# A change to a kernel

A Trainium2 kernel in raw Bass. Each change is traced through the code before it is run; then its result is given, and at the end why.

## The inputs

From the reference program:

~~~python
kernel_name = 'mk_flamingo_gated_d1_seqx_r4_e9f7d0'
~~~

The reference program's inputs, by name, type and shape:

~~~text
x: float32 [4, 512, 256]
ctx_1024: float32 [4, 512, 256]
mask_Bx1xSxS2_ik1: int32 [4, 1, 512, 512]
g_xattn: float32 [1]
g_ffn: float32 [1]
L0_xattn_adj: float32 [512, 512]
L0_xattn_Wq: float32 [256, 256]
L0_xattn_bq: float32 [256]
L0_xattn_Wk: float32 [256, 256]
L0_xattn_bk: float32 [256]
L0_xattn_Wv: float32 [256, 256]
L0_xattn_bv: float32 [256]
L0_xattn_Wo: float32 [256, 256]
L0_xattn_bo: float32 [256]
L0_ffn_gate_w: float32 [8, 256]
L0_ffn_w1: float32 [8, 256, 1024]
L0_ffn_b1: float32 [8, 1024]
L0_ffn_w2: float32 [8, 1024, 256]
L0_ffn_b2: float32 [8, 256]
~~~

## The kernel

This version passes the check below. Parts that the changes do not touch are left out, as marked.

~~~python
from contextlib import ExitStack
import concourse.bass as bass
from concourse import mybir
ALU = mybir.AluOpType
ACT = mybir.ActivationFunctionType
AX = mybir.AxisListType
F32 = mybir.dt.float32
BF16 = mybir.dt.bfloat16
I32 = mybir.dt.int32
ds = bass.ds
P = 128
EPS = 1e-5
SHUT = 1e28
BIG = 3e38
K_PARTS = (3, 3, 2)
PAIRS = sum(K_PARTS)
def build(nc, x, ctx_in, mask, g_xattn, g_ffn, adj, Wq, bq, Wk, bk, Wv, bv, Wo, bo,
          gate_w, w1, b1, w2, b2, out):
    B, S, E = x.shape
    X, _, DFF = w1.shape
    D = P // PAIRS
    H = E // D
    QT = S // P
    EC = E // P
    FC = DFF // P
    TOK = B * S
# ... lines 27 to 30 left out
    EARLY = -(-(KNOWN - X * (P - 1)) // P)
# ... lines 32 to 36 left out
    HG = 4
    ENTRY = 8
    NG = H // HG
    QH = 2
    GROUPS = QH * NG
    QPG = QT // QH
    TPG = QPG * HG
    TILES = GROUPS * TPG
    HALF = S // QH
    VW = 32
# ... lines 47 to 49 left out
    NB = 6
    NS = 3
    NTB = 2
# ... lines 53 to 62 left out
    def act_shifts(n, last=False):
        return sum(1 for i in range(n) if shift_on_act(i, last))
    def pool_shifts(n, last=False):
# ... lines 66 to 73 left out
    PRO = ["Wq", "Wk", "small", "next x", "next x", "next ctx", "next ctx", "next q", "next k", "next q", "next k",
           "Wv", "Wo", "gate"]
    PRE = len(PRO)
    FIRST_NEXT = PRO.index("next x")
    NEXT = 8
    TAIL_A = [(29, "out", 0), (33, "out", 1), (38, "normed", 0), (41, "normed", 1), (44, "gate", (0, 1)), (51, "rank", 0)]
# ... lines 80 to 107 stand in the diff
    FIRST_ABS_STEPS, FIRST_SHUT_STEPS = {1: 2, 4: 3}, {2: 2, 5: 3}
    MASK_STEPS, LATE_MASK_STEPS = {42: 0, 44: 1}, {13: 2, 15: 3}
# ... lines 110 to 112 left out
    LAST_SHIFT = len(LAST_USES) - PER
# ... lines 114 to 116 left out
    def ready(b, i):
        return b * PER + (PRE + i + 1)
# ... lines 119 to 124 left out
    with ExitStack() as st:
        def sb(name, shape, dt=F32):
            return st.enter_context(nc.sbuf_tensor(name, shape, dt))
# ... lines 128 to 138 left out
        vals = sb("vals", [P, QT, H, VW])
        o_sb = sb("o_sb", [P, NG, QH, HALF])
# ... lines 141 to 148 left out
        parts = sb("parts", [P, 2, 3, EC, S], BF16)
        rest = sb("rest", [P, S])
        wT = sb("wT", [P, 4, EC, E])
        minus_half = sb("minus_half", [P, QT])
        ident = sb("ident", [P, P])
        stats = sb("stats", [P, QT, 6])
        mv = sb("mv", [P, QT, 2])
        rstd = sb("rstd", [P, QT])
# ... lines 157 to 159 left out
        rowsp = early[0:2 * EC, 4 * E + P:5 * E].rearrange("c (g d h) -> c g d h", g=NQ, d=D)
# ... lines 161 to 168 left out
        bqc = colsm[:, X * FC:X * FC + EC]
        bkc = colsm[:, X * FC + EC:X * FC + 2 * EC]
# ... lines 171 to 179 stand in the diff
        hT = adjm[:].rearrange("p t s -> p (t s)").rearrange("p (u c t) -> p u c t", u=2, c=FC)
        xgT = xT[:].rearrange("p k (u t) -> p u k t", u=4)[:, 0:2]
# ... lines 182 to 186 left out
               xcin[:].rearrange("p w t e -> p (w t e)").rearrange("p (k f) -> p k f", k=EC), w1s[:, 3]]
        erow = [(spare[:, EC * DFF + 2 * E * u:EC * DFF + 2 * E * u + E],
# ... lines 189 to 194 stand in the diff
        ids = sb("ids", [P, B + 1, QT], I32)
        pair = sb("pair", [P, QT, ENTRY], I32)
# ... lines 197 to 205 left out
        ones = sb("ones", [P, P], BF16)
# ... lines 207 to 221 left out
        bank = [st.enter_context(nc.psum_tensor(f"bank{i}", [P, 512], F32)) for i in range(8)]
        sc_bank, tr_bank, pv_bank, sp_bank = bank[0:NS], bank[NS:NS + NTB], bank[5], bank[6:8]
# ... lines 224 to 233 left out
        (s_small, s_gatew, s_bcast, s_x, s_ctx, s_mask, s_const, s_m, s_stat, s_mv, s_rstd,
         s_xn, s_p0, s_rest, s_p1, s_parts, s_stack, s_adjm, s_penal, s_v, s_score,
         s_xT, s_masked, s_shact, s_shpool, s_trans, s_cact, s_abs, s_pv, s_osb, s_tg, s_vinit) = [
            sem(n) for n in (
                "small", "gatew", "bcast", "x", "ctx", "mask", "const", "m", "stat", "mv",
                "rstd", "xn", "p0", "rest", "p1", "parts", "stack", "adjm", "penal", "v",
# ... lines 240 to 243 left out
        s_adj, s_perm, s_issued = sem("adj"), sem("perm"), sem("issued")
        s_first = [sem(f"first{g}") for g in range(NG)]
# ... lines 246 to 254 stand in the diff
             "w2", "b2", "mx", "st", "wt")]
        r_slots = [sem("r_slots0"), sem("r_slots1")]
# ... lines 257 to 260 left out
        e_row, e_x1 = ([sem(f"e_{n}{u}") for u in range(EROWS)] for n in ("row", "x1"))
# ... lines 262 to 272 left out
        def early_y_bank(s):
            return (y_bank(0), y_bank(0), sp_bank[1][:, 0:E], y_bank(1), y_bank(0))[s]
        block = st.enter_context(nc.Block(no_gpsimd_drain=True))
        def wait_apart(eng, s, value):
# ... lines 277 to 283 stand in the diff
            return near * EC + m
        def stack_in(eng, par, t, g, m0, m1, ranks, done):
            pairs = [(q, k) for q, n in enumerate(K_PARTS) for k in range(n)]
            for rank in ranks:
                a = pairs[rank][t]
                eng.dma_start(
                    stack[rank:P:PAIRS, par, t, g * HG * EC:(g + 1) * HG * EC].rearrange(
                        "p o (h m) s -> p (o h) m s", m=EC)[:, :, m0:m1].rearrange("p h m s -> p h (m s)"),
                    parts[g * (P // NQ):(g + 1) * (P // NQ), t, a, m0:m1].rearrange("p m s -> p (m s)")).then_inc(done, 16)
        def heads_of(g):
            return g % NG if g < NG else HALF_ORDER[g % NG]
        def tile_of(n):
            g, r = divmod(n % TILES, TPG)
            qh, hg = g // NG, heads_of(g)
# ... lines 298 to 300 left out
        def _(sp):
# ... lines 302 to 316 left out
            for dst, src in ((bvb[:], bv), (bob[:], bo)):
                sp.dma_start(dst, src.rearrange("(o e) -> o e", o=1).to_broadcast([P, E])).then_inc(s_bcast, 16)
            for n, g in enumerate((g_xattn, g_ffn)):
                sp.dma_start(gr[:, n:n + 1], g.rearrange("(o e) -> o e", o=1).to_broadcast([P, 1])).then_inc(s_bcast, 16)
# ... lines 321 to 324 left out
            for m in range(EC):
                for g in range(NQ):
                    for t in range(2):
                        sp.wait_ge(s_parts, 2 * m + t + 1)
                        stack_in(sp, ds(0, 1), t, g, m, m + 1, range(FIRST_ACT[m * NQ + g] if t == 1 else 0, PAIRS),
                                 s_first[m * NQ + g])
                    if (m, g) == (0, 0):
                        sp.sem_inc(s_issued, 1)
            def load_xres(t, u):
                sp.dma_start(xres[:, u], xt_v[ds(t, 1)].rearrange("b p e -> p (b e)")).then_inc(t_x[u], 16)
            def rows_out(b, t, k):
                u = k % 2
                sp.wait_ge(t_row, b * 4 + k + 1)
                sp.dma_start(x1_d[ds((t + u) * P, P), :], rows[:, u, 0:E]).then_inc(t_out[u], 16)
                sp.dma_start(xn_d[ds((t + u) * P, P), :], rows[:, u, E:2 * E]).then_inc(t_out[u], 16)
            def compact(par, qh):
# ... lines 341 to 347 stand in the diff
                    sp.wait_ge(t_atT, b * 2)
                compact(par, 1)
            def compact_new(b, par):
                sp.wait_ge(s_osb, b * GROUPS + (NG + 1 + par))
                if par == 0:
                    sp.wait_ge(t_atT, b * 2 + 1)
                compact(par, 0)
            def next_xres(b, nxt, k):
                sp.wait_ge(t_x1, b * 4 + k + 1)
                if nxt is not None:
                    load_xres(nxt + k % 2, k % 2)
            def rows_free(b, k):
                for u in range(2):
                    sp.wait_ge(t_out[u], b * 64 + (16 * k + 32))
                    sp.wait_ge(t_x2T, b * 4 + k + u + 1)
                    sp.sem_inc(t_rowfree, 1)
# ... lines 364 to 377 left out
            for b in range(B - 1):
                t, par = b * QT, ds((b + 1) % 2, 1)
                if b == 0:
                    compact_old(0, 0)
# ... lines 382 to 387 stand in the diff
                for u in range(2):
                    next_xres(b, t, u)
                compact_new(b, 0)
                for u in range(2):
                    rows_out(b, (t + (NT - 2)) % NT, u)
                    sp.wait_ge(s_parts, (b + 1) * 4 + 3)
# ... lines 394 to 399 stand in the diff
                for u in range(2):
                    next_xres(b, t + 2, 2 + u)
                compact_old(b + 1, 0)
# ... lines 403 to 405 left out
            def load_w2(e):
# ... lines 407 to 412 stand in the diff
            for e in range(X // 2):
                load_w2(e)
            sp.wait_ge(s_adjm, B * QT)
            sp.dma_start(b2b, b2.rearrange("(o x) e -> o (x e)", o=1).to_broadcast([P, X * E]).rearrange(
                "p (x e) -> p x e", x=X)).then_inc(r_b2, 16)
            def early_w1(s):
                u = s % len(ew1)
                e = sp.value_load(eid[0:1, s:s + 1], min_val=0, max_val=X - 1)
# ... lines 421 to 426 stand in the diff
                early_w1(s)
            sp.wait_ge(r_scat, B * (16 * QT))
            for s in range(EARLY):
                at = sp.value_load(base_i[0:1, s:s + 1], min_val=0, max_val=X * TOK)
                sp.dma_start(slots[:, s], slot_d[ds(at, P), 0:2]).then_inc(e_slots, 16)
            sp.wait_ge(s_score, last * TILES + 6 * TILES // 8)
            for e in range(X // 2, X, 2):
# ... lines 434 to 440 stand in the diff
            for e in range(X // 2 + 1, X, 2):
                load_w2(e)
# ... lines 443 to 449 stand in the diff
            rows_out(B, NT - 2, 1)
            rows_free(B, 0)
            def load_slots(j, v, after=None):
                at = sp.value_load(base_i[0:1, ds(j + EARLY, 1)], min_val=0, max_val=X * TOK)
                if after is not None:
                    sp.wait_ge(f_xt, after + EARLY)
                sp.dma_start(slots[:, ds(j + EARLY, 1), :].rearrange("p s a -> p (s a)"),
                             slot_d[ds(at, P), 0:2]).then_inc(r_slots[v], 16)
# ... lines 458 to 478 left out
        def _(po):
            po.memset(ident[:], 0.0).then_inc(s_const, 1)
            po.memset(ones[:], 1.0).then_inc(s_const, 1)
# ... lines 482 to 484 left out
            po.affine_select(out=ident[:], in_=ident[:], compare_op=ALU.not_equal, fill=1.0, base=0,
                             pattern=[[-1, P]], channel_multiplier=1).then_inc(s_const, 1)
            po.memset(vals[:], 0.0).then_inc(s_vinit, 1)
            def norm(b):
                wait_apart(po, s_mv, b * QT + QT)
                po.tensor_scalar(mv[:, :, 1], mv[:, :, 1], EPS, None, ALU.add).then_inc(s_eps, 1)
                po.wait_ge(s_eps, b + 1)
                po.tensor_tensor(rstd[:], mv[:, :, 1], minus_half[:], ALU.pow).then_inc(s_rstd, 1)
# ... lines 493 to 499 stand in the diff
                    channel_multiplier=1).then_inc(s_const, 1)
# ... lines 501 to 518 left out
            po.memset(o_sb[:, :, 1, :], 1.0).then_inc(t_ones, 1)
            po.memset(logit[:], 0.0).then_inc(t_ones, 1)
# ... lines 521 to 528 left out
            def cast(b, i, t, m):
                wait_apart(po, s_md[i % 2], free(b, i) + 1)
                po.tensor_copy(parts[:, t, 1, m], rest[:]).then_inc(s_p1, 1)
            def split(t, m, nxt):
                po.wait_ge(s_p1, nxt * 4 + (2 * m + t + 1))
                po.tensor_tensor(parts[:, t, 2, m], rest[:], parts[:, t, 1, m], ALU.subtract).then_inc(s_parts, 1)
# ... lines 535 to 538 left out
            def tail_rstd(b, k):
                u = k % 2
                wait_apart(po, t_mv, b * 4 + k + 1)
                po.tensor_scalar(mv2[:, u, 1:2], mv2[:, u, 1:2], EPS, None, ALU.add).then_inc(t_eps, 1)
                po.wait_ge(t_eps, b * 4 + k + 1)
                po.tensor_tensor(rstd2[:, u:u + 1], mv2[:, u, 1:2], minus_half[:, 0:1],
                                 ALU.pow).then_inc(t_rstd, 1)
# ... lines 546 to 689 left out
        def _(pe):
            def bank_free(b, i):
                k = PRE + i
                if b > 0 or k >= 2:
                    pe.wait_ge(s_md[k % 2], free(b, i))
                return sp_bank[k % 2]
            pe.wait_ge(s_const, 3)
            def turn_w(w, i):
                pe.wait_ge(s_wraw[w], 16)
                o = bank_free(0, i)
                for k in range(EC):
                    for m in range(EC):
                        mm = pe.transpose(o[:, k * E + m * P:k * E + (m + 1) * P],
# ... lines 703 to 717 left out
            def turn_in(b, i, src, k):
                o = bank_free(b, i)
                for t in range(QT):
                    mm = pe.transpose(o[:, t * P:(t + 1) * P], src[:, t, k * P:(k + 1) * P], ident[:])
                mm.then_inc(s_m, 1)
            def project(b, i, w, src, m, k):
                o = bank_free(b, i) if k == 0 else sp_bank[i % 2]
                mm = pe.matmul(o[:], wT[:, w, k, m * P:(m + 1) * P], src[:, k],
# ... lines 726 to 750 left out
            def values(b, i, h):
                o = bank_free(b, i)
                for t in range(2):
                    for k in range(EC):
                        mm = pe.matmul(o[:, t * E:(t + 1) * E], cT[:, k, (2 * h + t) * P:(2 * h + t + 1) * P],
                                       wT[:, 2, k], start=k == 0, stop=k == EC - 1)
                mm.then_inc(s_m, 1)
            def tail_use(b, i, what, k):
                if what == "rank":
# ... lines 760 to 767 left out
                    for t in range(t0, t1 - 1):
                        for t2 in range(t + 1, t1):
                            mm = pe.matmul(o[:, t2 * X:(t2 + 1) * X], ones[:], onehot[:, t], start=False,
                                           stop=t == t1 - 2)
                    mm.then_inc(s_m, 1)
                    return
                if what == "gate":
                    pe.wait_ge(t_x2T, b * 4 + k[-1] + 1)
                    o = bank_free(b, i)
                    for j, kk in enumerate(k):
                        for c in range(EC):
                            mm = pe.matmul(o[:, j * X:(j + 1) * X], x2T[:, kk % 2, c], gateT[:, c],
                                           start=c == 0, stop=c == EC - 1)
# ... lines 781 to 788 stand in the diff
                if what == "normed":
                    pe.wait_ge(t_row, b * 4 + k + 1)
                    o = bank_free(b, i)
                    for c in range(EC):
                        mm = pe.transpose(o[:, c * P:(c + 1) * P], rows[:, u, E + c * P:E + (c + 1) * P],
                                          ident[:])
                mm.then_inc(s_m, 1)
            def scores(b, par, n):
# ... lines 797 to 803 left out
            def transposes(b, n):
# ... lines 805 to 811 left out
                for c in range(QT):
                    mm = pe.transpose(tr_bank[n % NTB][:, c * P:(c + 1) * P], prob[:, n % TILES % NB, c * P:(c + 1) * P],
                                      ident[:])
                mm.then_inc(s_trans, 1)
            def weigh(b, g, c):
                if c == 0:
                    pe.wait_ge(s_cact, b * TILES + TPG * (g + 1))
                    pe.wait_ge(s_osb, b * GROUPS + (g + 2))
                hg = heads_of(g)
                for j in range(HG):
                    mm = pe.matmul(pv_bank[32 * j:32 * j + 32, (g % 2) * HALF:(g % 2 + 1) * HALF],
                                   vals[:, c, hg * HG + j, :], pt[:, g % 2, c, j, :],
                                   start=c == 0, stop=c == QT - 1)
                if c == QT - 1:
                    mm.then_inc(s_pv, 1)
# ... lines 827 to 860 left out
            for n in range(LAG):
# ... lines 862 to 868 left out
                if n == GATE_STEP:
                    pe.wait_ge(s_gatew, 16)
                    o = bank_free(0, setup_at("gate"))
                    for k in range(EC):
                        mm = pe.transpose(o[:, k * X:(k + 1) * X], gate_r[:, k * P:(k + 1) * P], ident[0:X, 0:X])
                    mm.then_inc(s_m, 1)
# ... lines 875 to 877 left out
            def early_turn(s):
                pe.wait_ge(e_row[s % EROWS], 16 * (s // EROWS + 1))
                for k in range(EC):
                    mm = pe.transpose(xg_bank(s % 2)[:, k * P:(k + 1) * P],
                                      erow[s % EROWS][1][:, k * P:(k + 1) * P], ident[:])
                mm.then_inc(f_xt, 1)
            def early_hidden(s, half):
# ... lines 885 to 889 left out
                for c in range(half * FC // 2, (half + 1) * FC // 2):
                    for k in range(EC):
                        mm = pe.matmul(h_bank(u, c), ew1[w][:, k, c * P:(c + 1) * P], xgT[:, u, k],
                                       start=k == 0, stop=k == EC - 1)
                    mm.then_inc(f_h, 1)
# ... lines 895 to 898 left out
            def early_y(s, half):
                u = s % 2
                e = pe.value_load(eid[0:1, s:s + 1], min_val=0, max_val=X - 1)
                if half == 0:
                    pe.wait_ge(f_tmp, (1, 3, 3, 3, 4)[s])
                    if s in (2, 3):
                        pe.wait_ge(s_md[s % 2 ^ 1], tail_free(("gate", (0, 1)) if s == 2 else ("rank", 1)))
                    pe.wait_ge(r_w2, 16 * X)
                for c in range(half * FC // 2, (half + 1) * FC // 2):
                    pe.wait_ge(f_hT, s * FC + c + 1)
                    w = w2s[:, ds(e, 1), c, :].rearrange("p x e -> p (x e)")
                    mm = pe.matmul(early_y_bank(s), hT[:, u, c], w, start=c == 0, stop=c == FC - 1)
                if half == 1:
                    mm.then_inc(f_y, 1)
            def last_tail(what, k):
                tail_use(B, LAST_TAIL.index((what, k)) + LAST_SHIFT, what, k)
            for n in range(LAG, TILES + LT):
                step(B - 1, n, LAST_USES, True)
            pe.wait_ge(s_masked, B * TILES)
            for c in range(QT):
# ... lines 919 to 928 stand in the diff
            early_hidden(1, 1)
# ... lines 930 to 932 left out
            last_tail("normed", 0)
            last_tail("normed", 1)
            early_hidden(2, 0)
            last_tail("gate", (0, 1))
# ... lines 937 to 940 left out
            def turn_rows(i, v):
                pe.wait_ge(f_row[v], i * 16 + 16)
                for k in range(EC):
                    mm = pe.transpose(xg_bank((v + EARLY) % 2)[:, k * P:(k + 1) * P], rows[:, v, E + k * P:E + (k + 1) * P],
                                      ident[:])
                mm.then_inc(f_xt, 1)
# ... lines 947 to 956 left out
            def expert(j, i, v, last=False):
# ... lines 958 to 961 left out
                for c in range(FC):
                    for k in range(EC):
                        mm = pe.matmul(h_bank(u, c), w1s[:, v, k, c * P:(c + 1) * P], xgT[:, u, k],
                                       start=k == 0, stop=k == EC - 1)
                    mm.then_inc(f_h, 1)
# ... lines 967 to 969 left out
                for c in range(FC):
                    pe.wait_ge(f_hT, j * FC + (EARLY * FC + c + 1))
                    mm = pe.matmul(y_bank(u), hT[:, u, c],
                                   w2s[:, ds(e, 1), c, :].rearrange("p x e -> p (x e)"),
                                   start=c == 0, stop=c == FC - 1)
                mm.then_inc(f_y, 1)
# ... lines 976 to 983 left out
        def _(act):
            def turned_w(w, i):
                act.wait_ge(s_m, ready(0, i))
                act.activation(wT[:, w], sp_bank[i % 2][:].rearrange("p (k f) -> p k f", k=EC), ACT.Copy,
                               ).then_inc(s_md[i % 2], 1)
            def turned_heads(w, i):
                act.wait_ge(s_m, ready(0, i))
                act.activation(wT[:, w].rearrange("p k (g d h) -> p (k g) h d", g=E // (HG * D), d=D),
                               sp_bank[i % 2][:].rearrange("p (g h d) -> p g h d", h=HG, d=D), ACT.Copy,
                               scale=float(D) ** -0.5 if w == 0 else 1.0).then_inc(s_md[i % 2], 1)
            turned_heads(0, setup_at("Wq"))
            act.wait_ge(s_small, 48)
            act.activation(rowsp.rearrange("c g d h -> c g h d"), rowsq.rearrange("c (g h d) -> c g h d", h=HG, d=D),
                           ACT.Copy).then_inc(s_perm, 1)
            turned_heads(1, setup_at("Wk"))
            small = setup_at("small")
            act.wait_ge(s_m, ready(0, small))
            act.activation(colsm[:], sp_bank[small % 2][:, 0:X * FC + 2 * EC], ACT.Copy).then_inc(s_tg, 1)
            act.wait_ge(s_tg, 1)
            act.activation(bqc, bqc, ACT.Copy, scale=float(D) ** -0.5).then_inc(s_md[small % 2], 1)
            act.wait_ge(s_md[small % 2], free(0, small) + 1)
            def next_use(b, i, what, k, nxt):
                o = sp_bank[i % 2]
                act.wait_ge(s_m, ready(b, i))
                if what in ("next x", "next ctx"):
                    dst = xT if what == "next x" else cT
                    act.activation(dst[:, k], o[:], ACT.Copy).then_inc(s_xT, 1)
                    act.wait_ge(s_xT, nxt * 4 + (1 if what == "next x" else 3) + k)
                    act.sem_inc(s_md[i % 2], 1)
                else:
                    t = int(what == "next k")
                    if nxt == 1:
                        for g in range(NG):
                            act.wait_ge(s_first[g], FIRST)
                    if nxt > 1:
                        act.wait_ge(s_stack, (nxt - 1) * STACKED)
# ... lines 1020 to 1032 stand in the diff
            def take_abs(b, qt):
                if qt == 0:
                    act.wait_ge(s_mask, b * 16 + 16)
                act.activation(maski[:, qt].bitcast(F32), maski[:, qt], ACT.Abs).then_inc(s_abs, 1)
            def shut_out(b, qt):
                act.wait_ge(s_abs, b * QT + qt + 1)
                act.activation(maski[:, qt].bitcast(F32), maski[:, qt].bitcast(F32), ACT.Relu, scale=-SHUT,
                               bias=shut[:]).then_inc(s_penal, 1)
            def step(b, n, uses, last=False):
                c = n - LE
                if 0 <= c and (c < TILES or not last):
                    g, qt, q2, h, j = tile_of(c)
                    act.wait_ge(s_trans, b * TILES + c + 1)
                    if c >= 2 * TPG:
                        act.wait_ge(s_pv, b * GROUPS + (c // TPG - 1))
# ... lines 1048 to 1050 left out
                if n >= LO + TPG and (n - LO) % TPG == 0:
                    g = (n - LO) // TPG - 1
# ... lines 1053 to 1058 stand in the diff
                    take_abs(b + 1, ABS_STEPS[n])
                if n in SHUT_STEPS and not last:
# ... lines 1061 to 1078 left out
            for j, (n, what, k) in enumerate(NEXT_USES):
# ... lines 1080 to 1086 left out
                if (what, k) == ("next q", 1):
                    act.wait_ge(s_parts, 2)
                    stack_in(act, ds(0, 1), 1, 0, 0, 1, range(FIRST_ACT[0]), s_first[0])
            stack_in(act, ds(0, 1), 1, 1, 0, 1, range(FIRST_ACT[1]), s_first[1])
            for n in range(LAG):
# ... lines 1092 to 1100 left out
                if n == GATE_STEP:
                    gate = setup_at("gate")
                    act.wait_ge(s_m, ready(0, gate))
                    act.activation(gateT[:].rearrange("p k x -> p (k x)"), sp_bank[gate % 2][:, 0:EC * X],
                                   ACT.Copy).then_inc(s_md[gate % 2], 1)
# ... lines 1106 to 1110 left out
            def turned_rows(s, u):
                act.wait_ge(f_xt, s + 1)
                act.activation(xgT[:, u], xg_bank(u).rearrange("p (k q) -> p k q", k=EC),
                               ACT.Copy).then_inc(f_xgT, 1)
            def hidden(s, u, e, half):
                act.wait_ge(f_h, s * FC + (half + 1) * (FC // 2))
                for c in range(half * FC // 2, (half + 1) * FC // 2):
# ... lines 1118 to 1121 left out
            def last_tail(what, k):
                tail_use(B, LAST_TAIL.index((what, k)) + LAST_SHIFT, what, k)
            for n in range(LAG, TILES + LE):
# ... lines 1125 to 1130 stand in the diff
            route_exp(B, *RANKED[0])
            act.wait_ge(e_eid, 1)
            e = expert_of(0)
# ... lines 1134 to 1139 stand in the diff
            turned_rows(2, 0)
            last_tail("normed", 0)
            last_tail("normed", 1)
# ... lines 1143 to 1147 left out
            for s in range(3, EARLY):
                e = expert_of(s)
                for half in range(2):
# ... lines 1151 to 1168 left out
        def _(ve):
            def norm_stats(b, t):
# ... lines 1171 to 1173 left out
                ve.bn_aggr(mv[:, t], stats[:, t]).then_inc(s_mv, 1)
            def norm(b, t):
                ve.wait_ge(s_rstd, b + 1)
                ve.tensor_scalar(xin[:, t], xin[:, t], mv[:, t, 0:1], rstd[:, t:t + 1],
                                 ALU.subtract, ALU.mult).then_inc(s_xn, 1)
            def next_use(b, i, what, m, nxt):
# ... lines 1180 to 1184 left out
                if nxt > 0 or k > 1:
                    ve.wait_ge(s_parts, nxt * 4 + (k - 1))
                ve.scalar_tensor_tensor(out=rest[:], in0=sp_bank[i % 2][:], scalar=(bqc, bkc)[t][:, m:m + 1],
                                        in1=parts[:, t, 0, m], op0=ALU.add, op1=ALU.subtract
                                        ).then_inc(s_md[i % 2], 1)
            def values(b, i, h):
                ve.wait_ge(s_m, ready(b, i))
                for t in range(2):
                    ins = ve.tensor_tensor(vals[:, 2 * h + t, :, 0:D],
                                           sp_bank[i % 2][:, t * E:(t + 1) * E].rearrange("p (h d) -> p h d", d=D),
                                           bvb[:].rearrange("p (h d) -> p h d", d=D), ALU.add)
                    ins.then_inc((s_rest, s_v)[t], 1)
                ve.wait_ge(s_v, b * 2 + h + 1)
                ve.wait_ge(s_rest, b * 2 + h + 1)
# ... lines 1199 to 1204 stand in the diff
                    ve.wait_ge(s_m, ready(b, i))
                    ve.wait_ge(t_x[u], b * 32 + (8 * (k - u) + 16))
                    if b == 0 and k == 0:
                        ve.wait_ge(r_filled, 32)
                    ve.wait_ge(t_rowfree, b * 4 + k + 1)
                    ve.tensor_tensor(r[:, 0:E], o[:, 0:E], bob[:], ALU.add).then_inc(s_md[i % 2], 1)
                    ve.wait_ge(s_md[i % 2], free(b, i) + 1)
                    ve.scalar_tensor_tensor(out=r[:, 0:E], in0=r[:, 0:E], scalar=tg[:, 0:1], in1=xres[:, u],
                                            op0=ALU.mult, op1=ALU.add).then_inc(t_x1, 1)
                if what == "gate":
                    ve.wait_ge(s_m, ready(b, i))
                    t = (k[0] + 2) % 4
                    ve.tensor_copy(logit[:, t:t + len(k), :].rearrange("p t x -> p (t x)"),
                                   o[:, 0:len(k) * X]).then_inc(s_md[i % 2], 1)
                if what == "rank":
                    ve.wait_ge(s_m, ready(b, i))
                    if b < B:
                        place_tokens(b, i, o, b)
                    else:
                        if k == 1:
                            first = LAST_TAIL.index(("rank", 0)) + LAST_SHIFT
                            ve.wait_ge(s_md[first % 2], free(B, first) + 1)
                        place_tokens(b, i, o, b + k, *RANKED[k])
                        place_rest(b, b + k, *RANKED[k])
            def scale(b, half):
# ... lines 1230 to 1235 stand in the diff
                ve.wait_ge(t_x1, b * 4 + k + 1)
                ve.bn_stats(st2[:, u], rows[:, u, 0:E]).then_inc(t_stat, 1)
                wait_apart(ve, t_stat, b * 4 + k + 1)
                ve.bn_aggr(mv2[:, u], st2[:, u]).then_inc(t_mv, 1)
            def norm_row(b, k):
                u = k % 2
                r = rows[:, u]
                ve.wait_ge(t_rstd, b * 4 + k + 1)
                ve.tensor_scalar(r[:, E:2 * E], r[:, 0:E], mv2[:, u, 0:1], rstd2[:, u:u + 1],
                                 ALU.subtract, ALU.mult).then_inc(t_row, 1)
# ... lines 1246 to 1252 left out
            def link(ins, call):
                Links.k += 1
                ins.then_inc(r_dve, 1)
                ve.wait_ge(r_dve, call * ROUTE_LINKS + Links.k)
            def route_shift(b, gates, call, t0=0, t1=QT):
                for i in gates:
                    ve.wait_ge(s_md[i % 2], free(b, i) + 1)
# ... lines 1260 to 1337 left out
            def step(b, n, uses, last=False):
                if n < TILES or not last:
# ... lines 1340 to 1346 left out
                    ve.tensor_tensor_reduce(out=prob[:, m % NB], in0=sc_bank[m % NS][:], in1=adjm[:, qt],
                                            scale=-1.0, scalar=BIG, op0=ALU.add, op1=ALU.min,
                                            accum_out=negmax[:, m % NB:m % NB + 1]).then_inc(s_masked, 1)
                for i, what, k in at_step(uses, n - VE_AT):
                    if what == "values":
                        values(b, i, k)
                    elif not what.startswith("next"):
                        tail_use(b, i, what, k)
                for i, what, k in at_step(uses, n - VE_QK_AT):
                    next_use(b, i, what, k, b + 1)
# ... lines 1357 to 1362 stand in the diff
                    norm_row(b, ROW_STEPS[last][n])
                if n == SHIFT_STEP[last]:
                    route_shift(b, [last_gate_i if last else gate_i], b)
                if n == PICK_STEPS[last][0]:
                    route_tops(b)
                if n == PICK_STEPS[last][1]:
                    route_first(b, b)
                if n == PICK_STEPS[last][2]:
# ... lines 1371 to 1418 left out
            ve.wait_ge(s_md[small % 2], free(0, small) + 1)
            for j, (n, what, m) in enumerate(NEXT_USES):
                i = first_next(j)
                next_use(0, i, what, m, 0)
                if what in ("next q", "next k"):
                    t = int(what == "next k")
                    ve.wait_ge(s_md[i % 2], free(0, i) + 1)
                    ve.tensor_copy(parts[:, t, 1, m], rest[:]).then_inc(s_p1, 1)
                    ve.wait_ge(s_p1, 2 * m + t + 1)
                    ve.tensor_tensor(parts[:, t, 2, m], rest[:], parts[:, t, 1, m], ALU.subtract
                                     ).then_inc(s_parts, 1)
# ... lines 1430 to 1438 left out
            ve.wait_ge(s_vinit, 2)
            ve.wait_ge(s_const, 19)
            ve.wait_ge(t_ones, 2)
            ve.wait_ge(r_fill, 32)
            ve.sem_inc(t_rowfree, 2)
            ve.sem_inc(r_free, 1)
            ve.sem_inc(s_osb, 2)
# ... lines 1446 to 1450 left out
            ve.sem_inc(f_tmp, 2)
            def expert_out(s, e, y, x, o, w):
                ve.tensor_tensor(o, y, b2b[:, ds(e, 1), :].rearrange("p x e -> p (x e)"), ALU.add).then_inc(f_tmp, 1)
                ve.wait_ge(f_tmp, s + 3)
                ve.scalar_tensor_tensor(out=o, in0=o, scalar=w, in1=x, op0=ALU.mult, op1=ALU.add).then_inc(f_out, 1)
# ... lines 1456 to 1463 left out
            def last_tail(what, k):
# ... lines 1465 to 1472 stand in the diff
            for k in range(2):
                norm_row(B, k)
            early_out(0)
            last_gate = last_tail("gate", (0, 1))
# ... lines 1477 to 1480 left out
            last_rank = last_tail("rank", 1)
            early_out(1)
            linked = (B + 2) * ROUTE_LINKS
            def then(ins):
                nonlocal linked
                linked += 1
                ins.then_inc(r_dve, 1)
                ve.wait_ge(r_dve, linked)
            ve.wait_ge(s_md[last_rank % 2], free(B, last_rank) + 1)
# ... lines 1490 to 1514 left out
            def expert(j):
# ... lines 1516 to 1519 left out
                ve.scalar_tensor_tensor(out=rows[:, v, 0:E], in0=b2b[:, ds(e, 1), :].rearrange("p x e -> p (x e)"),
                                        scalar=w, in1=rows[:, v, 0:E], op0=ALU.mult, op1=ALU.add).then_inc(f_tmp, 1)
# ... lines 1522 to 1550 left out
~~~

## The check

Each version is built for the chip and then run in the instruction-level simulator with its race detector on. The run must end, and the outputs must be finite and agree with the reference within bounds. A version can fail by a data race, a semaphore race, a deadlock, NaN or inf, wrong values, a read of memory that it has not written, or a refusal by the build. The simulator fills memory that was never written with NaN and refuses most reads of bytes that still belong to an earlier tile.

## Change 1, to the kernel above

~~~diff
--- before.py
+++ after.py
@@ -80,28 +80,28 @@
     USES = sorted([(10, "values", 0), (11, "values", 1)] + TAIL_A
                   + [(12, "next x", 0), (14, "next x", 1), (17, "next ctx", 0), (19, "next ctx", 1),
                      (20, "next q", 0), (26, "next k", 0), (30, "next q", 1), (35, "next k", 1)]
-                  + [(53, "out", 2), (56, "out", 3), (61, "normed", 2), (63, "gate", (2,)), (65, "normed", 3),
+                  + [(54, "out", 2), (57, "out", 3), (62, "normed", 2), (64, "gate", (2,)), (65, "normed", 3),
                      (68, "gate", (3,))], key=lambda use: use[0])
-    LAST_USES = sorted([(10, "values", 0), (11, "values", 1), (20, "out", 0), (22, "out", 1), (27, "normed", 0), (29, "normed", 1),
-                        (31, "gate", (0, 1)), (39, "rank", 0), (52, "out", 2), (55, "out", 3), (60, "normed", 2), (62, "gate", (2,)),
+    LAST_USES = sorted([(10, "values", 0), (11, "values", 1), (22, "out", 0), (24, "out", 1), (29, "normed", 0), (31, "normed", 1),
+                        (33, "gate", (0, 1)), (41, "rank", 0), (52, "out", 2), (55, "out", 3), (60, "normed", 2), (62, "gate", (2,)),
                         (65, "normed", 3), (67, "gate", (3,))], key=lambda use: use[0])
-    LAST_TAIL = [("rank", 0), ("out", 0), ("out", 1),
+    LAST_TAIL = [("heads", 0), ("heads", 1), ("rank", 0), ("turn", 0), ("turn", 1), ("out", 0), ("out", 1),
                  ("normed", 0), ("normed", 1), ("gate", (0, 1)), ("rank", 1)]
     RANKED = ((0, 2), (2, 4))
     FIRST_RANK = (68, 70, 71, 72)
     NEXT_USES = [(k, w, a) for k, w, a in USES if w.startswith("next")]
     ACT_AT, VE_AT, ACT_QK_AT, VE_QK_AT = 1, 1, 2, 3
     OUT_STATS_AT = VE_AT + 1
-    SCALE_STEPS = ((20, 50), (17, 50))
-    OUT_RSTD = ({32: 0, 36: 1, 56: 2, 59: 3}, {23: 0, 25: 1, 55: 2, 59: 3})
-    ROW_STEPS = ({36: 0, 39: 1, 59: 2, 63: 3}, {25: 0, 27: 1, 57: 2, 61: 3})
-    SHIFT_STEP, EXP_STEP, PICK_STEPS = (45, 33), (46, 34), ((47, 48, 49), (35, 36, 37))
+    SUMS_STEPS, SCALE_STEPS = ((14, 47), (14, 46)), ((20, 52), (20, 50))
+    OUT_RSTD = ({32: 0, 36: 1, 57: 2, 60: 3}, {25: 0, 27: 1, 55: 2, 59: 3})
+    ROW_STEPS = ({36: 0, 39: 1, 60: 2, 63: 3}, {27: 0, 29: 1, 57: 2, 61: 3})
+    SHIFT_STEP, EXP_STEP, PICK_STEPS = (45, 35), (46, 36), ((47, 48, 49), (37, 38, 39))
     STATS_STEPS, RSTD_STEP, NORM_STEPS = (61, 62, 64, 65), 67, (69, 70, 72, 73)
     CAST_STEPS = {n + VE_QK_AT + 1: (i, w, a) for i, (n, w, a) in enumerate(USES)
                   if w in ("next q", "next k")}
     SPLIT_STEPS = {n + 1: use for n, use in CAST_STEPS.items()}
-    SLOT_STEPS, SCATTERED_STEP = ((54, 59, 62, 67), (41, 43, 46, 47)), (73, 60)
-    TABLE_STEPS = (41, 42, 43, 44, 45, 48, 49, 50, 51, 52, 65, 66)
+    SLOT_STEPS, SCATTERED_STEP = ((54, 59, 62, 67), (43, 45, 48, 49)), (73, 60)
+    TABLE_STEPS = (43, 44, 45, 46, 47, 49, 50, 51, 52, 53, 65, 66)
     INDEX_STEP, NORMED_STEPS = TILES - 5, (TILES - 5, TILES - 2)
     ABS_STEPS = {29: 0, 34: 1, 40: 2, 45: 3}
     SHUT_STEPS = {31: 0, 36: 1, 44: 2, 48: 3}
@@ -171,9 +171,11 @@
         rows = sb("rows", [P, 2, 2 * E])
         xres = sb("xres", [P, 2, E])
         oc = sb("oc", [P, EC, HALF])
+        rc = rest[0:H, 0:HALF]
         rs = sb("rs", [P, EC, HALF])
         atT = sb("atT", [P, EC, HALF])
         x2T = sb("x2T", [P, 2, EC, P])
+        attn = oc
         zrow = atT[0:1, 0]
         gate_r = oc[0:X, 0]
         b2b = maski[:].rearrange("p t s -> p (t s)").bitcast(F32).rearrange("p (x e) -> p x e", x=X)
@@ -189,6 +191,7 @@
                  spare[:, EC * DFF + 2 * E * u + E:EC * DFF + 2 * E * (u + 1)]) for u in range(2)]
         erow.append((xT[:, 0, S - E:S], xT[:, 1, S - E:S]))
         erow += [(o_sb[:, 2 * u, 0, :], o_sb[:, 2 * u + 1, 0, :]) for u in range(2)]
+        rinv = sb("rinv", [P, 2, H])
         st2 = sb("st2", [P, 2, 6])
         mv2 = sb("mv2", [P, 2, 2])
         rstd2 = sb("rstd2", [P, 2])
@@ -246,9 +249,9 @@
         r_fill, r_filled = sem("r_fill"), sem("r_filled")
         s_eps, t_eps, s_half = sem("eps"), sem("t_eps"), sem("half")
         s_md = [sem("md0"), sem("md1")]
-        (t_comp, t_rinv, t_atT, t_x1, t_stat, t_mv, t_rstd, t_row, t_x2T, t_rowfree, r_dve, t_ones) = [
+        (t_comp, t_sums, t_over, t_rc, t_rinv, t_attn, t_atT, t_x1, t_stat, t_mv, t_rstd, t_row, t_x2T, t_rowfree, r_dve, t_ones) = [
             sem("t_" + n) for n in (
-                "comp", "rinv", "atT", "x1", "stat", "mv", "rstd", "row", "x2T", "rowfree", "r_dve", "ones")]
+                "comp", "sums", "over", "rc", "rinv", "attn", "atT", "x1", "stat", "mv", "rstd", "row", "x2T", "rowfree", "r_dve", "ones")]
         (r_exp, r_sub, r_oh, r_pair, r_scat, r_free, r_ids, r_init, r_eid, r_w2,
          r_b2, r_mx, r_st, r_wt) = [sem("r_" + n) for n in (
              "exp", "sub", "oh", "pair", "scat", "free", "ids", "init", "eid",
@@ -277,7 +280,8 @@
             eng.wait_ge(s, value)
             eng.sem_inc(s_waited[eng is nc.vector], 1)
         FIRST = 16 * 2 * PAIRS
-        COMPACT = 16 * 2 * 2 * HG
+        COMPACT = 16 * 2 * HG
+        SPREAD = 16 * NG
         STACKED = NQ * FIRST
         def place_of(h):
             m, near = divmod(h, H // EC)
@@ -341,7 +345,14 @@
                 for j in range(HG):
                     to = slice(par * P // 2 + j * D, par * P // 2 + (j + 1) * D)
                     sp.dma_start(oc[to], o_sb[j * VW:j * VW + D, par::2, qh]).then_inc(t_comp, 16)
-                    sp.dma_start(rs[to], o_sb[j * VW + D:(j + 1) * VW, par::2, qh]).then_inc(t_comp, 16)
+                if par == 1:
+                    sp.dma_start(rc, o_sb[D:P:VW, :, qh]).then_inc(t_sums, 16)
+            def spread(b, half):
+                sp.wait_ge(t_rc, b * 2 + (half + 1))
+                for a in range(NG):
+                    at = a % 2 * P // 2
+                    sp.dma_start(rs[at:at + P // 2, a // 2], rc[a:H:NG].rearrange("j (o q) -> j o q", o=1).to_broadcast(
+                        [HG, D, HALF])).then_inc(t_over, 16)
             def compact_old(b, par):
                 sp.wait_ge(s_osb, b * GROUPS + (2 if par == 1 or b == 0 else 0))
                 if par == 0 and b > 0:
@@ -382,6 +393,7 @@
                 compact_old(b, 1)
                 sp.wait_ge(s_adjm, b * QT + QT)
                 sp.dma_start(maski[:], m_v[ds(b + 1, 1)].rearrange("b p t e -> p (b t) e")).then_inc(s_mask, 16)
+                spread(b, 0)
                 if b + 2 < B:
                     load_x(b + 2)
                     load_ctx(b + 2)
@@ -394,6 +406,7 @@
                     stack_in(sp, par, 0, u, 0, EC, range(PAIRS), s_stack)
                 rows_free(b, 0)
                 compact_new(b, 1)
+                spread(b, 1)
                 sp.wait_ge(s_parts, (b + 1) * 4 + 4)
                 for g in range(NQ):
                     stack_in(sp, par, 1, g, 0, EC, range(PAIRS), s_stack)
@@ -407,6 +420,7 @@
                 sp.dma_start(w2s[:, e], w2[e].rearrange("(c p) f -> p c f", p=P)).then_inc(r_w2, 16)
             last = B - 1
             compact_old(last, 1)
+            spread(last, 0)
             tail_pair(last, last * QT - 2, 0, last * QT)
             compact_new(last, 0)
             sp.wait_ge(s_score, last * TILES)
@@ -421,6 +435,7 @@
                 sp.dma_start(ew1[u], w1_v[ds(e, 1)].rearrange("x p k f -> p (x k) f")).then_inc(e_w1[u], 16)
             sp.wait_ge(s_stack, last * STACKED)
             compact_new(last, 1)
+            spread(last, 1)
             sp.wait_ge(e_eid, 1)
             sp.wait_ge(s_xT, B * 4)
             for s in range(3):
@@ -434,7 +449,6 @@
                 load_w2(e)
             for k in range(2, 4):
                 next_xres(last, last * QT + 2, k)
-            compact_old(B, 0)
             for k in range(2, 4):
                 rows_out(last, last * QT, k)
             sp.wait_ge(s_score, B * TILES)
@@ -443,7 +457,6 @@
             rows_free(last, 2)
             sp.wait_ge(s_pv, B * GROUPS)
             early_w1(3)
-            compact_old(B, 1)
             sp.wait_ge(f_h, FC)
             early_w1(4)
             rows_out(B, NT - 2, 0)
@@ -493,7 +506,7 @@
             po.wait_ge(s_half, 2)
             norm(0)
             po.wait_ge(s_vinit, 1)
-            po.memset(vals[:, :, :, D:VW], 1.0).then_inc(s_vinit, 1)
+            po.memset(vals[:, :, :, D:D + 1], 1.0).then_inc(s_vinit, 1)
             po.affine_select(out=ltri[:], in_=ones[:], compare_op=ALU.is_gt, fill=0.0, base=0,
                              pattern=[[1, P]], channel_multiplier=-1).then_inc(s_const, 1)
             po.iota(ids[:].rearrange("p b t -> p (b t)"), pattern=[[P, (B + 1) * QT]], base=-S,
@@ -781,8 +794,18 @@
                     mm.then_inc(s_m, 1)
                     return
                 u = k % 2
+                if what == "heads":
+                    o = bank_free(b, i)
+                    for a in range(NG):
+                        mm = pe.transpose(o[:, a * P:(a + 1) * P], o_sb[:, a, 1, u * P:(u + 1) * P],
+                                          ident[:])
+                if what == "turn":
+                    pe.wait_ge(t_attn, k + 1)
+                    o = bank_free(b, i)
+                    for c in range(EC):
+                        mm = pe.transpose(o[:, c * P:(c + 1) * P], attn[:, u, c * P:(c + 1) * P], ident[:])
                 if what == "out":
-                    pe.wait_ge(t_atT, b * 2 + (k // 2 + 1))
+                    pe.wait_ge(t_atT, b * 2 + (k // 2 + 1 if b < B else k + 1))
                     o = bank_free(b, i)
                     for c in range(EC):
                         mm = pe.matmul(o[:, 0:E], atT[:, c, u * P:(u + 1) * P], wT[:, 3, c], start=c == 0, stop=c == EC - 1)
@@ -919,10 +942,15 @@
                 weigh(B - 1, GROUPS - 1, c)
             pe.wait_ge(e_eid, 1)
             early_turn(0)
+            pe.wait_ge(s_osb, B * GROUPS + 2)
+            last_tail("heads", 0)
+            last_tail("heads", 1)
             early_hidden(0, 0)
             early_turn(1)
             early_hidden(0, 1)
             last_tail("rank", 0)
+            last_tail("turn", 0)
+            last_tail("turn", 1)
             early_hidden(1, 0)
             last_tail("out", 0)
             last_tail("out", 1)
@@ -1020,13 +1048,18 @@
                     act.activation(parts[:, t, 0, k], o[:], ACT.Identity,
                                    bias=(bqc, bkc)[t][:, k:k + 1]).then_inc(s_p0, 1)
             def tail_use(b, i, what, k):
-                if what != "normed":
-                    return
-                act.wait_ge(s_m, ready(b, i))
-                act.activation(x2T[:, k % 2], sp_bank[i % 2][:, 0:E].rearrange("p (k q) -> p k q", k=EC),
-                               ACT.Copy).then_inc(t_x2T, 1)
-                act.wait_ge(t_x2T, b * 4 + k + 1)
-                act.sem_inc(s_md[i % 2], 1)
+                if what == "turn":
+                    act.wait_ge(s_m, ready(b, i))
+                    act.activation(atT[:, :, k * P:(k + 1) * P], sp_bank[i % 2][:, 0:E].rearrange("p (k q) -> p k q", k=EC),
+                                   ACT.Copy).then_inc(t_atT, 1)
+                    act.wait_ge(t_atT, b * 2 + (k + 1))
+                    act.sem_inc(s_md[i % 2], 1)
+                if what == "normed":
+                    act.wait_ge(s_m, ready(b, i))
+                    act.activation(x2T[:, k % 2], sp_bank[i % 2][:, 0:E].rearrange("p (k q) -> p k q", k=EC),
+                                   ACT.Copy).then_inc(t_x2T, 1)
+                    act.wait_ge(t_x2T, b * 4 + k + 1)
+                    act.sem_inc(s_md[i % 2], 1)
             def route_exp(call, t0=0, t1=QT):
                 act.wait_ge(r_sub, call + 1)
                 act.activation(logit[:, t0:t1], logit[:, t0:t1], ACT.Exp).then_inc(r_exp, 1)
@@ -1053,6 +1086,7 @@
                     act.wait_ge(s_pv, b * GROUPS + g + 1)
                     if b > 0 or g >= NG:
                         act.wait_ge(t_comp, COMPACT * (b * 2 + g // NG))
+                        act.wait_ge(t_sums, 16 * (b * 2 + g // NG))
                     act.activation(o_sb[:, heads_of(g), g // NG], pv_bank[:, (g % 2) * HALF:(g % 2 + 1) * HALF],
                                    ACT.Copy).then_inc(s_osb, 1)
                 if n in ABS_STEPS and not last:
@@ -1125,6 +1159,7 @@
                 step(B - 1, n, LAST_USES, True)
             act.wait_ge(s_pv, B * GROUPS)
             act.wait_ge(t_comp, COMPACT * (B * 2 - 1))
+            act.wait_ge(t_sums, 16 * (B * 2 - 1))
             act.activation(o_sb[:, heads_of(GROUPS - 1), (GROUPS - 1) // NG],
                            pv_bank[:, (GROUPS - 1) % 2 * HALF:((GROUPS - 1) % 2 + 1) * HALF], ACT.Copy).then_inc(s_osb, 1)
             turned_rows(0, 0)
@@ -1134,6 +1169,8 @@
             hidden(0, 0, e, 0)
             turned_rows(1, 1)
             hidden(0, 0, e, 1)
+            last_tail("turn", 0)
+            last_tail("turn", 1)
             e = expert_of(1)
             hidden(1, 1, e, 0)
             hidden(1, 1, e, 1)
@@ -1199,6 +1236,17 @@
                 ve.sem_inc(s_md[i % 2], 1)
             def tail_use(b, i, what, k):
                 o = sp_bank[i % 2]
+                if what == "heads":
+                    u = k % 2
+                    o4 = o[:].rearrange("p (h w) -> p h w", w=VW)
+                    ve.wait_ge(s_m, ready(b, i))
+                    ve.reciprocal(rinv[:, u], o4[:, :, D]).then_inc(t_rinv, 1)
+                    ve.wait_ge(t_rinv, k + 1)
+                    ve.tensor_tensor(attn[:, u].rearrange("p (h d) -> p h d", d=D), o4[:, :, 0:D],
+                                     rinv[:, u].rearrange("p (h o) -> p h o", o=1).to_broadcast([P, H, D]),
+                                     ALU.mult).then_inc(t_attn, 1)
+                    ve.wait_ge(t_attn, k + 1)
+                    ve.sem_inc(s_md[i % 2], 1)
                 if what == "out":
                     u = k % 2
                     r = rows[:, u]
@@ -1230,6 +1278,13 @@
                 ve.wait_ge(t_comp, COMPACT * (b * 2 + (half + 1)))
                 ve.reciprocal(rs[:], rs[:]).then_inc(t_rinv, 1)
                 ve.wait_ge(t_rinv, b * 2 + (half + 1))
+                ve.tensor_tensor(atT[:], oc[:], rs[:], ALU.mult).then_inc(t_atT, 1)
+            def invert(b, half):
+                ve.wait_ge(t_sums, 16 * (b * 2 + (half + 1)))
+                ve.reciprocal(rc, rc).then_inc(t_rc, 1)
+            def scale(b, half):
+                ve.wait_ge(t_comp, COMPACT * (b * 2 + (half + 1)))
+                ve.wait_ge(t_over, SPREAD * (b * 2 + (half + 1)))
                 ve.tensor_tensor(atT[:], oc[:], rs[:], ALU.mult).then_inc(t_atT, 1)
             def row_stats(b, k):
                 u = k % 2
@@ -1357,6 +1412,8 @@
                 for i, what, k in at_step(uses, n - OUT_STATS_AT):
                     if what == "out":
                         row_stats(b, k)
+                if n in SUMS_STEPS[last]:
+                    invert(b, SUMS_STEPS[last].index(n))
                 if n in SCALE_STEPS[last]:
                     scale(b, SCALE_STEPS[last].index(n))
                 if n in ROW_STEPS[last]:
@@ -1465,8 +1522,9 @@
                 tail_use(B, LAST_TAIL.index((what, k)) + LAST_SHIFT, what, k)
                 return LAST_TAIL.index((what, k)) + LAST_SHIFT
             ve.wait_ge(r_b2, 16)
+            last_tail("heads", 0)
+            last_tail("heads", 1)
             last_tail("rank", 0)
-            scale(B, 0)
             for k in range(2):
                 last_tail("out", k)
                 row_stats(B, k)
~~~

### Trace

1. Hunks, in order.
 - Schedules: `USES`, `LAST_USES`, `LAST_TAIL` (four new uses), and the step tables; `SUMS_STEPS` is new.
 - `rc = rest[0:H, 0:HALF]` and `attn = oc` are aliases; `rinv` is new, 128 bytes a partition.
 - Semaphores `t_sums`, `t_over`, `t_rc`, `t_attn` are added; `COMPACT` is halved; `SPREAD` is new.
 - SP: `compact` loads sums into `rc` once per half; `spread` broadcasts `rc` into `rs`; `compact_old(B, ...)` is removed.
 - Pool: ones go only in column D of `vals`.
 - PE, ACT, VE: "heads" and "turn" for the last half; ACT waits on `t_sums`; `invert` and a second `scale` are added.

2. Sizes. A bank of 512 holds `EC*E`, with E = EC·128, so E = 256 and EC = 2. D = 128//8 = 16, H = 16, NG = 4. `S` fills a bank: S = 512, QT = 4, HALF = 256, TPG = 8, TILES = 64, GROUPS = 8. SBUF growth is small.

3. Do the new DMAs have the right layout? `o_sb[D:P:VW, :, qh]` is partitions 16, 48, 80, 112 by 4 by 256; `rc` is 16 by 256, so row j·4+a. `rc[a:H:NG]` takes the four j of group a, repeated 16 times: 64 rows, into `rs[at:at + P // 2, a // 2]`. `oc` has head (a, j) at partition (a%2)·64+16j, index a//2. They match. `stack_in` also pairs differently split shapes of equal count. Closed.

4. Counts. `t_comp`: 2 parities × 4 j × 16 = 128 = `COMPACT`. `t_sums`: 16 per half. `t_over`: 4 × 16 = 64 = `SPREAD`. ACT's `16 * (b * 2 + g // NG)` for g < 4 needs the halves through new(b-1), and for g ≥ 4 also old(b). Correct. The next half's first compaction waits `t_atT`, which follows VE's waits on `t_sums` (through `t_rc`) and `t_over`, so increments of two halves do not mix.

5. Is the retained first `scale` harmful? The second `def scale` replaces it, so `t_rinv` is raised only by "heads", and `t_rinv, k + 1` is 1 then 2. Closed.

6. The last half. "heads" turns four 128-column blocks; column a·128+32j+w is head a·4+j, so `o4[:, :, D]` is the sum and the first 16 columns are values. `attn[:, u]` is 256 wide in natural feature order; "turn" puts feature c·128+p in `atT[:, c]`, the order of step 3. The multiply has one PSUM tensor input, which the Trainium skill's PSUM page allows. Every column of `o_sb` is written, since `vals` is zeroed first.

7. Does the tail deadlock or use a wrong bank? The PE order is heads 0, 1, rank 0, turn 0, 1, out 0, 1, as in `LAST_TAIL`. Bank reuse: rank 0 after heads 0 (VE), turn 0 after heads 1 (VE), turn 1 after rank 0 (VE), out 0 after turn 0 (ACT). Each use raises `s_md` once. Gate moves from index 5 to 9 and rank 1 from 6 to 10, same parity, so the bank tests in `early_y` keep their banks. `t_atT` reaches 2B+1 and 2B+2 for out 0 and out 1. ACT reaches "turn" after `hidden(0, 0, e, 1)`, whose matmuls PE issues earlier. Closed.

8. `rc` shares bytes with `rest`. Half 0: `rc` is inverted at VE step 14, and VE at step 20 waits `t_over`; the first write of `rest` by "next q" 0 is VE step 20+3 = 23. The earlier side is closed too: SP passed `s_parts` ≥ 4 in the setup loop, or `(b + 1) * 4 + 4` in the previous trip.

9. Half 1, for b < B-1. The write is in `compact_new(b, 1)`: `sp.dma_start(rc, o_sb[D:P:VW, :, qh])`. The last use of `rest` in the batch is "next k" 1 at 35: VE writes at 38, Pool `cast` reads at 39, Pool `split` reads at 40 and raises `s_parts` to (b+1)·4+4. SP has waited only `s_parts, (b + 1) * 4 + 3` before this DMA; `sp.wait_ge(s_parts, (b + 1) * 4 + 4)` comes after `spread(b, 1)`. Does another wait cover the split?

10. The `s_osb` wait. `b * GROUPS + (NG + 1 + par)` is 8b+6; with the initial 2 that is four groups. ACT copies group 3 at step LO+32. The step loop must contain both step 10 ("values") and step 73 (`SCATTERED_STEP`); 64 steps from LAG give LAG = 10. Group 7 is copied at LO+64, which must be at most 73, so LO ≤ 9 and group 3 comes by step 41.

11. What does ACT know of Pool by then? Through `s_trans` it knows the shift of tile 41-LE. Shift, transpose and ACT copy appear to be successive stages; if each is at least one step later, that Pool shift is at step 39 or earlier, before the split at 40. The exact lags are left out.

12. The `rows_free(b, 0)` wait. `t_x2T` ≥ 4b+2 comes from "normed" 1: PE step 41, ACT step 42. PE's `bank_free` there waits `s_md` of the use two earlier, which is "next k" 1. That proves VE's write of `rest` and not Pool's reads, since `cast` itself starts from that same `s_md`. By the argument of step 11 the shift behind ACT's step 42 is Pool step 40 at the latest, and it would have to stand after the split. `t_out` rests on `t_row` from VE step 39, and `t_rstd` from Pool step 36. None covers the split.

13. So on the printed waits, the DMA write of partitions 0-15, columns 0-255 of `rest` is unordered with `split(..)` reading `rest[:]`. The passing code never wrote `rest` by DMA. In the last batch there are no "next" uses, so only earlier batches are exposed.

14. Remaining. The `vals` change leaves zeros in columns 17-31, which nothing divides by. `erow` 3 and 4 overwrite `o_sb[..., 0, :]`; the wait guarding them is left out. The row steps keep their order: out 2 at 54, its stats 56, rstd 57, row 60, normed 62.

15. Weighing. Layout, counts, banks and the tail order hold. The weak place is `rc` inside `rest` in the second half: the wait that would order it stands after the DMA, and the other waits seem to reach no later than Pool step 40. Pool's lags are unseen, which leaves a chance of an order. The forecast is a data race between SP's sums DMA and Pool's split.

Verdict before the run: it fails with a data race (chance of passing: 40 in 100).

### Result

The version failed with a data race.

~~~text
RaceCondition: Single-core race (core 0)
WRITE(rest) without proper synchronization with prior op READ(rest) which is Pool instruction #89, but this WRITE is only synchronized with Pool instructions through #85. The current op is SDMA packets on HWDGE queue of SP (qSPDynamicHW) engines 0,1,2,3 (#122 on engine 0).
Prior Instruction I-1058 :  PL TensorTensor wait:S[p1]>=8 out=[dt.bfloat16@parts_set+5632:[[6144, 128], [1, 512]]] in=[dt.float32@rest_set:[[512, 128], [1, 512]], dt.bfloat16@parts_set+4608:[[6144, 128], [1, 512]]] op=AluOpType.subtract  update:S[parts]++1
Current Instruction I-206 :  SP DMACopy out=[dt.float32@rest_set:[[512, 16], [1, 1], [1, 256]]] in=[dt.float32@o_sb_set+32768:[[65536, 4], [512, 4], [1, 256]]] queue=qSPDynamicHW mode=Copy oob_is_err=True cce_op=AluOpType.bypass single_packet=False ant_dge_precooked=False  update:S[t_sums]+=16
~~~

## Trying a fix

Steps 9 and 13 found this fault. READ(rest) is Pool's split, #89, with `S[p1]>=8`; WRITE(rest) is SP's 16-partition DMA raising `t_sums`, synchronized only through Pool #85. The `s_parts` wait must precede `compact_new(b, 1)`; other printed `rc` writes already follow their splits.

~~~diff
--- before.py
+++ after.py
@@ -406,7 +406,7 @@
                     stack_in(sp, par, 0, u, 0, EC, range(PAIRS), s_stack)
                 rows_free(b, 0)
+                sp.wait_ge(s_parts, (b + 1) * 4 + 4)
                 compact_new(b, 1)
                 spread(b, 1)
-                sp.wait_ge(s_parts, (b + 1) * 4 + 4)
                 for g in range(NQ):
                     stack_in(sp, par, 1, g, 0, EC, range(PAIRS), s_stack)
~~~

With the wait first, the DMA follows Pool's last split, and through it the cast and VE's write of `rest`. No count changes. The split at step 40 needs neither these sums, first used at step 47, nor the later stack loads, so no deadlock cycle appears. The remaining risk is a second fault in the tail, where the left-out guard of `erow` 3 and 4 may not cover the new reads of `o_sb`. Chance of passing: 80 in 100.

The patched version passed the check.

The pass confirms that waiting for `(b + 1) * 4 + 4` before `compact_new(b, 1)` orders the sums DMA after the last split, and that no further fault appears in the check; the patched version was not run on a chip. The patch cures the fault and keeps the whole change. It gives up issuing the value copies into `oc` before that split. A wait for that count directly before the `rc` DMA, in this call alone, would spare them (not run). `compact` also serves the last batch, which has no "next" uses, so there a wait for `(b + 1) * 4 + 4` would never be met.

## Why change 1 failed

A DMA may overwrite a scratch buffer that another engine reads only once its issuer is ordered after the completion of that engine's last read of it, for instance by a wait on a count which that read raises or through a chain of other waits. The rule comes from the code and the message; the Trainium skill's overview also says that engines run independently and synchronize only through semaphores. A chip would be exposed too: the sums could land in `rest` before Pool reads it (not run). Before the change, the printed `compact` sent the sums to `rs`, not `rest`.

The trace in hindsight. Steps 9 and 12 decided it and hold: step 9 set the wait at +3 against the DMA and the wait at +4 behind it, and step 12 found that `rows_free` does not cover the split. Steps 10 and 11 rested on inferred lags and an assumed one-step spacing, since Pool's loop is left out. The message settles that doubt: Pool was known only through #85, four short of #89. The patched version's pass supports steps 3 to 7 within the simulator. The guard for `erow` 3 and 4 in step 14 remains unprinted, though the patched version met no fault there.

To carry over. When a change places new DMA data in a scratch buffer that another engine still reads, check for each reuse that the DMA's issuer has already waited, directly or through other engines' waits, for the last reader to complete. A correct wait that stands after the DMA, or one for the count just below, does not order it.
